# Mixture-of-experts FFN followed by a linear layer with gated low-rank adapters

A Trainium2 kernel in raw Bass, and a series of changes to it. Each change is traced through the code, then its result is given.

The first phase conditions the tokens, routes them over 64 experts, gathers up to 256 tokens per expert and adds the weighted expert results into `acc`; fp32 operands are split into a high and a low part and multiplied as three products. The second phase multiplies `W` into the base weight, the router and the adapter matrices, giving `MH` and `ML`, and then runs 32 token tiles through them. TensorE transposes and multiplies, ScalarE copies the high part out of PSUM, VectorE subtracts to get the low part, and the sync queue refills the six slots of `x1`. The tensors `WH`, `WL`, `BH` and `BL` are released before the later ones are allocated, so their bytes are reused. Work on different engines is ordered by counting semaphores such as `s_m`, `s_ml`, `s_xf`, `s_xl` and `s_lbl`.

## The inputs

The reference program's inputs, by name, type and shape:

~~~text
x: float32 [32, 128, 1024]
itok_B_1_198: int32 [32]
itok_B_0_6: int32 [32]
L0_cond_weights: float32 [200, 128, 128]
L0_ffn_gate_w: float32 [64, 1024]
L0_ffn_wg: float32 [64, 1024, 384]
L0_ffn_wu: float32 [64, 1024, 384]
L0_ffn_wd: float32 [64, 384, 1024]
L1_cond_W: float32 [1024, 1024]
L1_cond_A: float32 [8, 16, 1024]
L1_cond_Bm: float32 [8, 1024, 16]
L1_cond_scalings: float32 [8]
L1_ffn_base_w: float32 [1024, 1024]
L1_ffn_base_b: float32 [1024]
L1_ffn_router_w: float32 [8, 1024]
L1_ffn_router_b: float32 [8]
L1_ffn_lora_A: float32 [8, 1024, 16]
L1_ffn_lora_B: float32 [8, 16, 1024]
~~~

## The kernel

This version passes the check below. Parts that the changes do not touch are left out, as marked.

~~~python
from contextlib import ExitStack
import concourse.bass as bass
from concourse import mybir
F32 = mybir.dt.float32
F32R = mybir.dt.float32r
BF16 = mybir.dt.bfloat16
I32 = mybir.dt.int32
ALU = mybir.AluOpType
ACT = mybir.ActivationFunctionType
AX_X = mybir.AxisListType.X
P = 128
NB = 32
D = 1024
E = 64
I = 384
CAP = 256
TOK = NB * P
NA = 8
R = 16
NX = D + NA + NA * R
CG = [(0, 384), (384, 768), (768, NX)]
UN = 1536
NRAW = 4
NHL = 8
NY = 4
NS = 3
FILL = 4
ZMIN = -87.8
class Count:
    def __init__(self, eng, sem):
        self.eng, self.sem, self.n = eng, sem, 0
    def mark(self, ins):
        self.n += 1
        ins.then_inc(self.sem, 1)
        return self.n
    def link(self, ins):
        self.eng.wait_ge(self.sem, self.mark(ins))
def adaln_ffn_kernel(nc, x, cond, adap, w0, gate_w, wg, wu, wd, W, A, Bm, scal,
# ... lines 39 to 42 left out
    yd = nc.dram_tensor("yd", (TOK + 2 * P, D), F32, kind="Internal").ap()
    yd4 = yd.rearrange("t (f s) -> (t f) s", f=4)
    wdr = nc.dram_tensor("wdr", (TOK + 2 * P, E), F32, kind="Internal").ap()
    acc = nc.dram_tensor("accd", (TOK + 2 * P, D), F32, kind="Internal").ap()
    tab = nc.dram_tensor("tabd", (E * NB + 1, P), F32, kind="Internal").ap()
    tab_v = tab[0:E * NB, :].rearrange("(e i) t -> i e t", i=NB)
    with ExitStack() as ctx:
        def sb(name, shape, dt, stack=None):
            return (stack or ctx).enter_context(nc.sbuf_tensor(name, shape, dt))
        def sem(name):
            return ctx.enter_context(nc.semaphore(name))
        ps = ctx.enter_context(nc.psum_tensor("ps", [P, 8, 512], F32))
        def bank(b, a=0, z=512, p=P):
            return ps[0:p, b, a:z]
# ... lines 57 to 74 left out
        HR = sb("HR", [P, NHL, UN], F32R, moe)
        LR = sb("LR", [P, NHL, UN], F32R, moe)
# ... lines 77 to 108 left out
        XR = sb("XR", [P, 2, 4, 8, 32], F32, moe)
# ... lines 110 to 113 left out
        XH = sb("XH", [P, 2, 2, 8, P], F32R, moe)
        XL = sb("XL", [P, 2, 2, 8, P], F32R, moe)
        sil = sb("sil", [P, 2, I], F32, moe)
        prod = sb("prod", [P, 2, 3, P], F32, moe)
        hH = sb("hH", [P, 2, 3, P], F32R, moe)
        hL = sb("hL", [P, 2, 3, P], F32R, moe)
        G = sb("G", [P, 2, 2, P], F32, moe)
        Gj = sb("Gj", [P, 2, P], F32, moe)
        cnt = sb("cnt", [P, 2], F32, moe)
        ot = sb("ot", [P, 2, D], F32, moe)
        moe.close()
        x1 = sb("x1", [P, 6, D], F32)
        MH = sb("MH", [P, 9, NX], F32R)
        ML = sb("ML", [P, 9, NX], F32R)
        pre = ExitStack()
        WH = sb("WH", [P, 2, 8, P], F32R, pre)
        WL = sb("WL", [P, 2, 8, P], F32R, pre)
        BH = sb("BH", [P, 8, NX], F32R, pre)
        BL = sb("BL", [P, 8, NX], F32R, pre)
        pre.close()
        ar, lb = x1[:, 4, :], x1[:, 5, :]
        def wr(k):
            return x1[:, 2 + k % 2, :].rearrange("p (q d) -> p q d", q=8)
        xTH = sb("xTH", [P, 2, 8, 2 * P], F32R)
        xTL = sb("xTL", [P, 2, 8, 2 * P], F32R)
        ATH = sb("ATH", [P, 8, P], F32R)
        ATL = sb("ATL", [P, 8, P], F32R)
        lbH = sb("lbH", [P, D], F32R)
        lbL = sb("lbL", [P, D], F32R)
        bias = sb("bias", [P, D], F32)
        rb = sb("rb", [P, NA], F32)
        xaH = sb("xaH", [P, 2, 2 * P], F32R)
        xaL = sb("xaL", [P, 2, 2 * P], F32R)
        lg2 = sb("lg2", [P, NA], F32)
        mx2 = sb("mx2", [P, 1], F32)
        z2 = sb("z2", [P, 14], F32)
        t8 = sb("t8", [P, 8], F32)
        zr2 = sb("zr2", [P, 14], F32)
        e2 = sb("e2", [P, 2, NA], F32)
        g2 = sb("g2", [P, NA], F32)
        sm2 = sb("sm2", [P, 2], F32)
        gate = sb("gate", [P, NA], F32)
        mg = sb("mg", [P, P], F32)
        mgH = sb("mgH", [P, P], F32R)
        mgL = sb("mgL", [P, P], F32R)
        osb = sb("osb", [P, 3, D], F32)
        d_small, d_bc, d_gw, d_la = sem("d_small"), sem("d_bc"), sem("d_gw"), sem("d_la")
# ... lines 161 to 169 left out
        WG = [(b, b + 1) for b in range(4)] + [(b, b + 7) for b in range(4, NB, 7)]
# ... lines 171 to 173 left out
        s_Y, s_yr, s_T, s_yT, s_lg = sem("s_Y"), sem("s_yr"), sem("s_T"), sem("s_yT"), sem("s_lg")
        s_z, s_e, s_wy, s_mask, s_cum = sem("s_z"), sem("s_e"), sem("s_wy"), sem("s_mask"), sem("s_cum")
        s_cte, s_cb, s_idx = sem("s_cte"), sem("s_cb"), sem("s_idx")
        d_raw = [sem(f"d_raw{i}") for i in range(NRAW)]
        s_H, s_L, s_k, s_dn = sem("s_H"), sem("s_L"), sem("s_k"), sem("s_dn")
        s_f, s_fh, s_fl = sem("s_f"), sem("s_fh"), sem("s_fl")
        s_sl, s_hp, s_out, s_tok, s_wc = sem("s_sl"), sem("s_hp"), sem("s_out"), sem("s_tok"), sem("s_wc")
        d_g = [sem(f"d_g{i}") for i in range(2)]
        d_xg = [sem(f"d_xg{i}") for i in range(2)]
        d_wg = [sem(f"d_wg{i}") for i in range(2)]
        s_vt, s_vh, s_vl, s_i4, s_gwp = sem("s_vt"), sem("s_vh"), sem("s_vl"), sem("s_i4"), sem("s_gwp")
        d_sc = sem("d_sc")
        d_bw = [sem(f"d_bw{i}") for i in range(2)]
        d_wr = [sem(f"d_wr{i}") for i in range(2)]
        s_bf, s_bh, s_bl, s_wh, s_wl = sem("s_bf"), sem("s_bh"), sem("s_bl"), sem("s_wh"), sem("s_wl")
        s_m, s_mh, s_ml = sem("s_m"), sem("s_mh"), sem("s_ml")
        d_ab, d_bi = sem("d_ab"), sem("d_bi")
        d_x1 = [sem(f"d_x1{i}") for i in range(6)]
        d_o = [sem(f"d_o{i}") for i in range(3)]
        s_at, s_ath, s_atl, s_lbh, s_lbl = sem("s_at"), sem("s_ath"), sem("s_atl"), sem("s_lbh"), sem("s_lbl")
        s_xf, s_xh, s_xl = sem("s_xf"), sem("s_xh"), sem("s_xl")
        s_xa, s_xah, s_xal = sem("s_xa"), sem("s_xah"), sem("s_xal")
        s_mm, s_z2, s_e2, s_mg, s_mt, s_mth, s_mtl = [sem(n) for n in ("s_mm", "s_z2", "s_e2", "s_mg", "s_mt", "s_mth", "s_mtl")]
        s_lo, s_fin, s_pb, s_pad = sem("s_lo"), sem("s_fin"), sem("s_pb"), sem("s_pad")
        units, pos = [], {}
        def stream(kinds, e):
            for k in kinds:
                pos[(k, e)] = len(units)
                units.append((k, e))
        stream(["gA", "uA", "gB", "uB"], 0)
        for e in range(1, E):
# ... lines 205 to 207 left out
        def unit_src(n):
            k, e = units[n]
            h = 0 if k[1] == "A" else UN
            if k[0] == "d":
                v = wd[e].rearrange("(p j) h -> p (j h)", j=3)
            else:
                v = (wg if k[0] == "g" else wu)[e].rearrange("(p k) i -> p (k i)", k=8)
            return v[:, h:h + UN]
        def wait_retired(eng, n):
            k, e = units[n]
            if k[0] == "d":
                eng.wait_ge(s_dn, 4 * (e + 1))
            else:
                eng.wait_ge(s_k, 2 * e + (1 if k[1] == "A" else 2))
        BF = [6, 7, 0, 1, 2, 3, 4, 5]
        fq = {}
        for e in range(2):
            fq[("i", e)] = len(fq)
        for e in range(E):
            if e + 2 < E:
                fq[("i", e + 2)] = len(fq)
            for c in range(2):
                fq[("h", e, c)] = len(fq)
        def bcast(ap1, n):
            return ap1.rearrange("(a n) -> a n", a=1).to_broadcast([P, n])
        block = ctx.enter_context(nc.Block())
        @block.sync
        def _(eng):
# ... lines 236 to 241 left out
            def load_unit(n):
                if n >= NRAW:
                    eng.wait_ge(s_L, n - NRAW + 1)
                eng.dma_start(raw[:, n % NRAW, :], unit_src(n)).then_inc(d_raw[n % NRAW], 16)
# ... lines 246 to 266 left out
            def fill(n):
                i = rest[n]
                if n >= 2:
                    eng.wait_ge(d_ad[n % 2], 16 * (n // 2))
                eng.dma_start(acc[i * P:(i + 1) * P, :], x_r[i * P:(i + 1) * P, :]).then_inc(d_ad[n % 2], 16)
# ... lines 272 to 288 left out
            eng.wait_ge(s_L, len(units))
            eng.dma_start(x1[0:NA, 0, :], router_w).then_inc(d_bw[0], 16)
            eng.dma_start(x1[:, 1, :], base_w[0:P, :]).then_inc(d_bw[1], 16)
            def load_w(k):
                eng.dma_start(wr(k), W.rearrange("(q p) d -> p q d", p=P)[:, :, k * P:(k + 1) * P])\
                   .then_inc(d_wr[k % 2], 16)
            load_w(0)
            load_w(1)
            for j in range(1, 8):
                eng.wait_ge(s_bf, 1 + 2 * (j - 1))
                eng.dma_start(x1[:, (j + 1) % 2, :], base_w[j * P:(j + 1) * P, :]).then_inc(d_bw[(j + 1) % 2], 16)
            eng.dma_start(ar, A.rearrange("a r d -> (a r) d")).then_inc(d_ab, 16)
            eng.dma_start(lb, lora_B.rearrange("e r d -> (e r) d")).then_inc(d_ab, 16)
            for k in range(2, 8):
                eng.wait_ge(s_wl, k - 1)
                load_w(k)
            def load_x(t):
                eng.dma_start(x1[:, t % 6, :], acc[t * P:(t + 1) * P, :]).then_inc(d_x1[t % 6], 16)
            eng.wait_ge(d_sc, 32 * E)
            eng.wait_ge(s_bf, 17)
# ... lines 309 to 315 left out
            eng.dma_start(rb[:, :], bcast(router_b, NA)).then_inc(d_bi, 16)
            eng.wait_ge(s_at, 2)
            eng.wait_ge(s_lbl, 1)
            for t in range(4, NB + 6):
                if t >= 6:
                    eng.wait_ge(s_fin, 2 * (t - 5))
                    eng.dma_start(out_r[(t - 6) * P:(t - 5) * P, :], osb[:, t % 3, :]).then_inc(d_o[t % 3], 16)
                if t < NB:
                    eng.dma_start(x1[:, t % 6, :], acc[t * P:(t + 1) * P, :]).then_inc(d_x1[t % 6], 16)
            for s in range(3):
                eng.wait_ge(d_o[s], 16 * len(range(s, NB, 3)))
        @block.gpsimd
        def _(eng):
# ... lines 329 to 381 left out
            def gather_w(e):
                if e >= 2:
                    eng.wait_ge(s_wc, e - 1)
                else:
                    eng.wait_ge(d_wy, 16 * NB // 4)
                for c in range(2):
                    eng.indirect_dma_start(Wg[:, e % 2, c, :], None, wdr,
                                           bass.IndirectOffsetOnAxis(ap=toki[:, c * E + e:c * E + e + 1], axis=0))\
                       .then_inc(d_wg[e % 2], 16)
            def scatter(e):
                if e >= 1:
                    eng.wait_ge(d_sc, 32 * e)
                else:
                    for s in range(2):
                        eng.wait_ge(d_ad[s], 16 * ((4 - NS) * (NB // 4) // 2))
                for c in range(2):
                    eng.wait_ge(s_out, 4 * e + 2 * c + 2)
                    eng.indirect_dma_start(acc, bass.IndirectOffsetOnAxis(ap=toki[:, c * E + e:c * E + e + 1], axis=0),
                                           ot[:, c, :], None, compute_op=ALU.add).then_inc(d_sc, 16)
# ... lines 401 to 417 left out
            for t in range(NB):
                eng.wait_ge(d_x1[t % 6], 16 * (t // 6 + 1))
                eng.wait_ge(s_xf, 2 * (t + 1))
                eng.tensor_tensor(x1[:, t % 6, :], x1[:, t % 6, :], bias[:, :], ALU.add).then_inc(s_pb, 1)
        @block.tensor
        def _(eng):
            eng.wait_ge(s_cst, 1)
            eng.wait_ge(s_gwp, 1)
            for k in range(8):
                mm = eng.transpose(bank(4, k * E, (k + 1) * E), gwp[:, k * P:(k + 1) * P], ident[0:E, 0:E])
            mm.then_inc(s_gt, 1)
            def condition(i):
                g = wgroup[i]
                eng.wait_ge(d_w[g], 16 * (WG[g][1] - WG[g][0]))
                eng.wait_ge(d_x[i % 4], 16 * (i // 4 + 1))
                for h in range(2):
                    if i:
                        eng.wait_ge(s_yr, 2 * i - 1 + h)
                    eng.matmul(bank(h), wall[:, i % 16, :], xt[:, i % 4, h * 512:(h + 1) * 512],
                               start=True, stop=True).then_inc(s_Y, 1)
            def turn(i):
                eng.wait_ge(s_yr, 2 * i + 2)
                for f in range(2):
                    n = 2 * i + f
                    if n >= 2:
                        eng.wait_ge(s_yT, n - 1)
                    for q in range(4):
                        k = 4 * f + q
                        mm = eng.transpose(bank(2 + f, q * P, (q + 1) * P), yrow[:, i % NY, k * P:(k + 1) * P],
                                           ident[:, :])
                    mm.then_inc(s_T, 1)
            def logits(i):
                if i == 0:
                    eng.wait_ge(s_gte, 1)
                eng.wait_ge(s_yT, 2 * i + 2)
                if i >= 2:
                    eng.wait_ge(s_lgc, i - 1)
                for k in range(8):
                    mm = eng.matmul(bank(4 + i % 2, 0, E), yT[:, i % 2, k, :], gT[:, k, 0:E], start=(k == 0), stop=(k == 7))
                mm.then_inc(s_lg, 1)
            def counts(i):
                eng.wait_ge(s_mask, 2 * i + 2)
                if i >= 2:
                    eng.wait_ge(s_cte, i - 1)
                b = 6 + i % 2
                eng.matmul(bank(b, 0, P, E), mask[:, i % 4, :], tri[:, :], start=True, stop=(i == 0))
                if i:
                    eng.matmul(bank(b, 0, P, E), macc[:, (i - 1) % 4, :], ones[:, :], start=False, stop=True)
                eng.matmul(bank(b, P, P + E), ones[:, :], macc[:, i % 4, :], start=True, stop=True)\
                   .then_inc(s_cum, 1)
# ... lines 468 to 476 left out
            def repeat(e):
                q = fq[("i", e)]
                if q >= 2:
                    eng.wait_ge(s_fl, q - 1)
                else:
                    eng.wait_ge(s_cte, NB)
                eng.wait_ge(s_tok, 2 * e + 2)
                eng.matmul(bank(6 + q % 2, 0, 8), rep[:, :], tokq[:, e % 4, :], start=True, stop=True)\
                   .then_inc(s_f, 1)
            def turn_h(e, c):
                q = fq[("h", e, c)]
                eng.wait_ge(s_fl, q - 1)
                eng.wait_ge(s_hp, 2 * e + c + 1)
                for j in range(3):
                    mm = eng.transpose(bank(6 + q % 2, j * P, (j + 1) * P), prod[:, c, j, :], ident[:, :])
                mm.then_inc(s_f, 1)
            def up(e):
                if e >= 1:
# ... lines 495 to 499 left out
                for k, cs in order:
# ... lines 501 to 514 left out
                    if k in (3, 7) and cs[-1] == 1:
                        mm.then_inc(s_k, 1)
                    if k == (1 if e else 7) and cs[-1] == 1 and e + 2 < E:
                        repeat(e + 2)
            def down(e):
                eng.wait_ge(s_fl, fq[("h", e, 1)] + 1)
                eng.wait_ge(s_L, pos[("dB", e)] + 1)
                for c in range(2):
                    for h in range(2):
# ... lines 524 to 526 left out
                        for j in range(3):
# ... lines 528 to 530 left out
                            for m, (X, Wt) in enumerate([(hH, HR), (hL, HR), (hH, LR)]):
                                mm = eng.matmul(bank(4 + h), X[:, c, j, :], Wt[:, s, f:f + 512],
                                                start=(j == 0 and m == 0), stop=(j == 2 and m == 2))
                        mm.then_inc(s_dn, 1)
            repeat(0)
            repeat(1)
# ... lines 537 to 544 left out
            eng.wait_ge(s_fl, len(fq))
            eng.wait_ge(d_bw[0], 16)
            for q in range(8):
                mm = eng.transpose(bank(BF[0], q * NA, (q + 1) * NA), x1[0:NA, 0, q * P:(q + 1) * P],
                                   ident[0:NA, 0:NA])
            mm.then_inc(s_bf, 1)
            for j in range(8):
                s = (j + 1) % 2
                eng.wait_ge(d_bw[s], 16 * (1 + (j + 1) // 2 if s == 0 else j // 2 + 1))
                for f in range(2):
                    n = 1 + 2 * j + f
                    if n == 6:
                        eng.wait_ge(s_out, 4 * E)
                    if n >= 8:
                        eng.wait_ge(s_bl, n - 6)
                    for r in range(4):
                        q = 4 * f + r
                        mm = eng.transpose(bank(BF[n % 8], r * P, (r + 1) * P), x1[:, s, q * P:(q + 1) * P],
                                           ident[:, :])
                    mm.then_inc(s_bf, 1)
            eng.wait_ge(s_bl, 18)
            for k in range(9):
                eng.wait_ge(s_wl, k + 1)
                if k >= 2:
                    eng.wait_ge(s_ml, k - 1)
                b0 = 3 * (k % 2)
                for q in range(8):
                    for m, (X, Y) in enumerate([(WH, BH), (WH, BL), (WL, BH)]):
                        for g, (a, z) in enumerate(CG):
                            mm = eng.matmul(bank(b0 + g, 0, z - a), X[:, k % 2, q, :], Y[:, q, a:z],
                                            start=(q == 0 and m == 0), stop=(q == 7 and m == 2))
                mm.then_inc(s_m, 1)
            eng.wait_ge(d_ab, 32)
            for f in range(2):
                for r in range(4):
                    k = 4 * f + r
                    mm = eng.transpose(bank(6 + f, r * P, (r + 1) * P), ar[:, k * P:(k + 1) * P], ident[:, :])
                mm.then_inc(s_at, 1)
            def turn_t(t, f):
                n = 2 * t + f
                if f == 0:
                    eng.wait_ge(d_x1[t % 6], 16 * (t // 6 + 1))
                if n:
                    eng.wait_ge(s_xl, n)
                else:
                    eng.wait_ge(s_atl, 2)
                for r in range(4):
                    k = 4 * f + r
                    mm = eng.transpose(bank(6, r * P, (r + 1) * P), x1[:, t % 6, k * P:(k + 1) * P], ident[:, :])
                mm.then_inc(s_xf, 1)
            def adapter(g):
                eng.wait_ge(s_xl, 4 * (g + 1))
                if g:
                    eng.wait_ge(s_xal, 2 * g)
                    eng.wait_ge(s_mtl, 2 * g - 1)
                for k in range(8):
                    for m, (X, Y) in enumerate([(ATH, xTH), (ATH, xTL), (ATL, xTH)]):
                        mm = eng.matmul(bank(7, 0, 256), X[:, k, :], Y[:, g % 2, k, :],
                                        start=(k == 0 and m == 0), stop=(k == 7 and m == 2))
                mm.then_inc(s_xa, 1)
            def turn_m(t):
                eng.wait_ge(s_mg, t + 1)
                eng.wait_ge(s_xal, 2 * min((t + 1) // 2 + 1, NB // 2))
                if t:
                    eng.wait_ge(s_mtl, t)
                eng.transpose(bank(7, 256, 384), mg[:, :], ident[:, :]).then_inc(s_mt, 1)
            def lora(t):
                eng.wait_ge(s_mtl, t + 1)
                b0 = 3 * (t % 2)
                for m, (X, Y) in enumerate([(mgH, lbH), (mgH, lbL), (mgL, lbH)]):
                    for g, (a, z) in enumerate(CG):
                        z = min(z, D)
                        mm = eng.matmul(bank(b0 + g, 0, z - a), X[:, :], Y[:, a:z], start=False, stop=(m == 2),
                                        skip_group_check=True)
                mm.then_inc(s_lo, 1)
            for t in range(2):
                for f in range(2):
                    turn_t(t, f)
            adapter(0)
            for t in range(NB):
                g, o = t // 2, (t % 2) * P
                if t >= 2:
                    eng.wait_ge(s_fin, 2 * (t - 1))
                else:
                    eng.wait_ge(s_ml, 9)
                if t == 0:
                    eng.wait_ge(s_lbl, 1)
                b0 = 3 * (t % 2)
                for k in range(9):
                    if k == 8:
                        eng.wait_ge(s_xal, 2 * (g + 1))
                        ops = [(xaH[:, g % 2, o:o + P], MH), (xaH[:, g % 2, o:o + P], ML), (xaL[:, g % 2, o:o + P], MH)]
                    else:
                        xh, xl = xTH[:, g % 2, k, o:o + P], xTL[:, g % 2, k, o:o + P]
                        ops = [(xh, MH), (xh, ML), (xl, MH)]
                    for m, (X, Y) in enumerate(ops):
                        for n, (a, z) in enumerate(CG):
                            mm = eng.matmul(bank(b0 + n, 0, z - a), X, Y[:, k, a:z],
                                            start=(k == 0 and m == 0), stop=(k == 8 and m == 2))
                    if k == 8:
                        mm.then_inc(s_mm, 1)
                    if k in (2, 5) and t + 2 < NB:
                        turn_t(t + 2, (k - 2) // 3)
# ... lines 648 to 656 left out
        def _(eng):
            def evac_y(i):
                if i >= NY:
                    eng.wait_ge(d_ys[i % NY], 16 * (i // NY))
                    eng.wait_ge(s_T, 2 * (i - NY) + 2)
                for h in range(2):
                    eng.wait_ge(s_Y, 2 * i + h + 1)
                    eng.activation(yrow[:, i % NY, :].rearrange("q (f j a) -> q f a j", f=4, j=8)[:, 2 * h:2 * h + 2],
                                   bank(h).rearrange("q (f a j) -> q f a j", f=2, j=8), ACT.Copy).then_inc(s_yr, 1)
            def store_y(i):
                eng.wait_ge(s_yr, 2 * i + 2)
                eng.dma_start(yd[i * P:(i + 1) * P, :], yrow[:, i % NY, :]).then_inc(d_ys[i % NY], 16)
            def copy_l(i):
                eng.wait_ge(s_lg, i + 1)
                if i >= 4:
                    eng.wait_ge(s_z, i - 3)
                eng.activation(lgs[:, i % 4, :], bank(4 + i % 2, 0, E), ACT.Copy).then_inc(s_lgc, 1)
            def exps(i):
                eng.wait_ge(s_z, i + 1)
                eng.activation(eb[:, i % 4, :], zz[:, i % 4, :], ACT.Exp).then_inc(s_e, 1)
            def copy_c(i):
                eng.wait_ge(s_cum, i + 1)
                if i >= 4:
                    eng.wait_ge(d_ts[i % 4], 16 * (i // 4))
                    eng.wait_ge(s_cb, i - 3)
                eng.activation(ct[:, i % 4, :], bank(6 + i % 2, 0, P, E), ACT.Copy)
                eng.activation(cb[:, i % 4, :], bank(6 + i % 2, P, P + E), ACT.Copy).then_inc(s_cte, 1)
            def store_c(i):
                eng.wait_ge(s_cte, i + 1)
                eng.dma_start(tab_v[i], ct[:, i % 4, :]).then_inc(d_ts[i % 4], 16)
            def store_w(i):
                eng.wait_ge(s_wy, i + 1)
                a = i - 3
                eng.dma_start(wdr[a * P:(i + 1) * P, :].rearrange("(b q) e -> q b e", q=P),
                              wy[:, a:i + 1, :]).then_inc(d_wy, 16)
# ... lines 692 to 706 left out
            def split(k, e):
                n = pos[(k, e)]
                eng.wait_ge(d_raw[n % NRAW], 16 * (n // NRAW + 1))
                if n >= NHL:
                    wait_retired(eng, n - NHL)
                eng.activation(HR[:, n % NHL, :], raw[:, n % NRAW, :], ACT.Copy).then_inc(s_H, 1)
            def high_x(e, c):
                eng.wait_ge(s_vt, 2 * e + c + 1)
                eng.activation(XH[:, e % 2, c, :, :].rearrange("p j (q t) -> p q j t", q=4), XR[:, c, :, :, :],
                               ACT.Copy).then_inc(s_vh, 1)
            def high_h(e, c):
                q = fq[("h", e, c)]
                eng.wait_ge(s_f, q + 1)
                eng.activation(hH[:, c, :, :], bank(6 + q % 2, 0, I), ACT.Copy).then_inc(s_fh, 1)
            def silu(e, c):
                eng.wait_ge(s_k, 2 * e + 2)
                if e:
                    eng.wait_ge(s_hp, 2 * (e - 1) + c + 1)
                eng.activation(sil[:, c, :], bank(2 * c, 0, I), ACT.Silu).then_inc(s_sl, 1)
            def result(e, c, h):
                if e:
                    eng.wait_ge(d_sc, 32 * e)
                eng.wait_ge(s_wc, e + 1)
                eng.wait_ge(s_dn, 4 * e + 2 * c + h + 1)
                eng.activation(ot[:, c, h * 512:(h + 1) * 512], bank(4 + h), ACT.Copy,
                               scale=wcol[:, c * E + e:c * E + e + 1]).then_inc(s_out, 1)
# ... lines 733 to 761 left out
            def high_w(k):
                if k < 8:
                    eng.wait_ge(d_wr[k % 2], 16 * (k // 2 + 1))
                    src = wr(k)
                else:
                    src = bmR[:, :, :, :].rearrange("p q a r -> p q (a r)")
                if k >= 2:
                    eng.wait_ge(s_m, k - 1)
                eng.activation(WH[:, k % 2, :, :], src, ACT.Copy).then_inc(s_wh, 1)
            eng.activation(BH[:, :, D + NA:NX], laR[:, :, :, :].rearrange("p q a r -> p q (a r)"), ACT.Copy)\
               .then_inc(s_bh, 1)
            for n in range(17):
                eng.wait_ge(s_bf, n + 1)
                if n == 0:
                    eng.activation(BH[:, :, D:D + NA], bank(6, 0, 64).rearrange("p (q a) -> p q a", q=8), ACT.Copy)\
                       .then_inc(s_bh, 1)
                else:
                    j, f = divmod(n - 1, 2)
                    eng.activation(BH[:, 4 * f:4 * f + 4, j * P:(j + 1) * P],
                                   bank(BF[n % 8]).rearrange("p (q n) -> p q n", q=4), ACT.Copy).then_inc(s_bh, 1)
            def high_m(k):
                eng.wait_ge(s_m, k + 1)
                b0 = 3 * (k % 2)
                eng.activation(MH[:, k, 0:768].rearrange("p (g n) -> p g n", g=2), ps[:, b0:b0 + 2, 0:384], ACT.Copy)
                eng.activation(MH[:, k, 768:NX], bank(b0 + 2, 0, NX - 768), ACT.Copy).then_inc(s_mh, 1)
            high_w(0)
            high_w(1)
            for k in range(9):
                high_m(k)
                if k + 2 < 9:
                    high_w(k + 2)
            eng.wait_ge(d_ab, 32)
            eng.activation(lbH[:, :], lb, ACT.Copy).then_inc(s_lbh, 1)
            for f in range(2):
                eng.wait_ge(s_at, f + 1)
                eng.activation(ATH[:, 4 * f:4 * f + 4, :], bank(6 + f), ACT.Copy).then_inc(s_ath, 1)
            def high_t(t, f):
                eng.wait_ge(s_xf, 2 * t + f + 1)
                g, o = t // 2, (t % 2) * P
                eng.activation(xTH[:, g % 2, 4 * f:4 * f + 4, o:o + P], bank(6).rearrange("p (k n) -> p k n", k=4),
                               ACT.Copy).then_inc(s_xh, 1)
            def high_a(g):
                eng.wait_ge(s_xa, g + 1)
                for o in range(2):
                    b = 2 * g + o
                    eng.activation(xaH[:, g % 2, o * P:(o + 1) * P], bank(7, o * P, (o + 1) * P), ACT.Copy,
                                   scale=mk[:, b:b + 1]).then_inc(s_xah, 1)
            def exp2(t):
                eng.wait_ge(s_z2, t + 1)
                if t >= 2:
                    eng.wait_ge(s_mg, t - 1)
                eng.activation(e2[:, t % 2, :], z2[:, 0:NA], ACT.Exp).then_inc(s_e2, 1)
            def high_g(t):
                eng.wait_ge(s_mt, t + 1)
                if t:
                    eng.wait_ge(s_lo, t)
                eng.activation(mgH[:, :], bank(7, 256, 384), ACT.Copy).then_inc(s_mth, 1)
            for t in range(2):
                for f in range(2):
                    high_t(t, f)
            high_a(0)
            for t in range(NB):
                if t:
                    exp2(t - 1)
                if t + 2 < NB:
                    high_t(t + 2, 0)
                if t:
                    high_g(t - 1)
                if t + 2 < NB:
                    high_t(t + 2, 1)
                if t % 2 and t + 1 < NB:
                    high_a(t // 2 + 1)
            exp2(NB - 1)
            high_g(NB - 1)
        @block.vector
        def _(eng):
# ... lines 838 to 850 left out
            for f in range(4):
                mm = eng.tensor_copy(gwp.rearrange("e (f j a) -> e f j a", f=4, j=8)[:, f],
                                     gw.rearrange("e (f a j) -> e f j a", f=4, j=8)[:, f])
            mm.then_inc(s_gwp, 1)
            eng.wait_ge(s_gt, 1)
            eng.tensor_copy(gT[:, :, 0:E], bank(4).rearrange("p (k e) -> p k e", k=8)).then_inc(s_gte, 1)
# ... lines 857 to 860 left out
            def evac_t(i, f):
                eng.wait_ge(s_T, 2 * i + f + 1)
                if i >= 2:
                    eng.wait_ge(s_lg, i - 1)
                eng.tensor_copy(yT[:, i % 2, 4 * f:4 * f + 4, :], bank(2 + f)).then_inc(s_yT, 1)
            seen = {}
            def top(i):
                eng.wait_ge(s_lgc, i + 1)
                seen["m", i] = ch.mark(eng.max(m8[:, i % 4, :], lgs[:, i % 4, :]))
            def shift(i):
                eng.wait_ge(s_dv, seen["m", i])
                b = i % 4
                eng.tensor_scalar(z8[:, b, :], m8[:, b, :], m8[:, b, 0:1], ZMIN, ALU.subtract, ALU.max)
                eng.tensor_scalar(zz[:, b, :], lgs[:, b, :], m8[:, b, 0:1], ZMIN, ALU.subtract, ALU.max)\
                   .then_inc(s_z, 1)
            def choose(i):
                eng.wait_ge(s_z, i + 1)
                b = i % 4
                seen["r", i] = ch.mark(eng.match_replace(zr[:, b, :], z8[:, b, :], zz[:, b, :], 1.0))
# ... lines 880 to 891 left out
            def weigh(i):
                b = i % 4
                eng.wait_ge(s_e, i + 1)
                seen["w", i] = ch.mark(eng.scalar_tensor_tensor(
                    wm[:, b, :], zr[:, b, :], 0.5, eb[:, b, :], ALU.is_ge, ALU.mult, accum_out=sm[:, b:b + 1]))
            def invert(i):
                eng.wait_ge(s_dv, seen["w", i])
                b = i % 4
                seen["c", i] = ch.mark(eng.reciprocal(rc[:, b:b + 1], sm[:, b:b + 1]))
            def share(i):
                eng.wait_ge(s_dv, seen["c", i])
                b = i % 4
                eng.tensor_scalar(wy[:, i, :], wm[:, b, :], rc[:, b:b + 1], None, ALU.mult).then_inc(s_wy, 1)
            def tiles(i):
                eng.wait_ge(s_cte, i + 1)
                if i:
                    eng.wait_ge(s_cb, i)
                eng.scalar_tensor_tensor(tacc[:, 0, :], cb[:, i % 4, :], slot[:, 0:1], tacc[:, 0, :],
                                         ALU.is_le, ALU.add)
                eng.scalar_tensor_tensor(tacc[:, 1, :], cb[:, i % 4, :], slot[:, 1:2], tacc[:, 1, :],
                                         ALU.is_le, ALU.add).then_inc(s_cb, 1)
# ... lines 913 to 939 left out
            def split(k, e):
                n = pos[(k, e)]
                eng.wait_ge(s_H, n + 1)
                eng.tensor_tensor(LR[:, n % NHL, :], raw[:, n % NRAW, :], HR[:, n % NHL, :].bitcast(F32),
                                  ALU.subtract).then_inc(s_L, 1)
            def turn_x(e, c):
                eng.wait_ge(d_xg[c], 64 * (e + 1))
                if e:
                    eng.wait_ge(s_vl, 2 * (e - 1) + c + 1)
                eng.transpose(XR[:, c, :, :, :].rearrange("p q j t -> p (q j t)"),
                              Xg[:, c, :, :].rearrange("p q s -> p (q s)")).then_inc(s_vt, 1)
            def low_x(e, c):
                eng.wait_ge(s_vh, 2 * e + c + 1)
                eng.tensor_tensor(XL[:, e % 2, c, :, :].rearrange("p j (q t) -> p q j t", q=4), XR[:, c, :, :, :],
                                  XH[:, e % 2, c, :, :].rearrange("p j (q t) -> p q j t", q=4).bitcast(F32),
                                  ALU.subtract).then_inc(s_vl, 1)
            def index(e):
                q = fq[("i", e)]
                eng.wait_ge(s_f, q + 1)
                eng.tensor_scalar(idx4[:, e % 4, :], bank(6 + q % 2, 0, 8), 4.0, f4[:, 0:1], ALU.mult, ALU.add)\
                   .then_inc(s_i4, 1)
                eng.wait_ge(s_i4, e + 1)
                eng.engine_nop().then_inc(s_fl, 1)
            def low_h(e, c):
                q = fq[("h", e, c)]
                eng.wait_ge(s_fh, 2 * e + c + 1)
                eng.tensor_tensor(hL[:, c, :, :].rearrange("p k n -> p (k n)"), bank(6 + q % 2, 0, I),
                                  hH[:, c, :, :].rearrange("p k n -> p (k n)").bitcast(F32),
                                  ALU.subtract).then_inc(s_fl, 1)
            def product(e, c):
                eng.wait_ge(s_sl, 2 * e + c + 1)
                if e:
                    eng.wait_ge(s_f, fq[("h", e - 1, c)] + 1)
                eng.tensor_tensor(prod[:, c, :, :].rearrange("q j p -> q p j"),
                                  sil[:, c, :].rearrange("q (p j) -> q p j", j=3),
                                  bank(2 * c + 1, 0, I).rearrange("q (p j) -> q p j", j=3),
                                  ALU.mult).then_inc(s_hp, 1)
# ... lines 977 to 991 left out
            def column(e):
                eng.wait_ge(d_wg[e % 2], 32 * (e // 2 + 1))
                eng.tensor_copy(wcol[:, :].rearrange("p (c e) -> p c e", c=2)[:, :, e], Wg[:, e % 2, :, e])\
                   .then_inc(s_wc, 1)
# ... lines 996 to 1036 left out
            eng.wait_ge(s_bh, 1)
            eng.tensor_tensor(BL[:, :, D + NA:NX], laR[:, :, :, :].rearrange("p q a r -> p q (a r)"),
                              BH[:, :, D + NA:NX].bitcast(F32), ALU.subtract).then_inc(s_bl, 1)
            for n in range(17):
                eng.wait_ge(s_bh, n + 2)
                if n == 0:
                    ins = eng.tensor_tensor(BL[:, :, D:D + NA], bank(6, 0, 64).rearrange("p (q a) -> p q a", q=8),
                                            BH[:, :, D:D + NA].bitcast(F32), ALU.subtract)
                else:
                    j, f = divmod(n - 1, 2)
                    a = (slice(None), slice(4 * f, 4 * f + 4), slice(j * P, (j + 1) * P))
                    ins = eng.tensor_tensor(BL[a], bank(BF[n % 8]).rearrange("p (q n) -> p q n", q=4),
                                            BH[a].bitcast(F32), ALU.subtract)
                ins.then_inc(s_bl, 1)
            def low_w(k):
                eng.wait_ge(s_wh, k + 1)
                src = wr(k) if k < 8 else bmR[:, :, :, :].rearrange("p q a r -> p q (a r)")
                eng.tensor_tensor(WL[:, k % 2, :, :], src, WH[:, k % 2, :, :].bitcast(F32), ALU.subtract)\
                   .then_inc(s_wl, 1)
            def low_m(k):
                eng.wait_ge(s_mh, k + 1)
                b0 = 3 * (k % 2)
                eng.tensor_tensor(ML[:, k, 0:768].rearrange("p (g n) -> p g n", g=2), ps[:, b0:b0 + 2, 0:384],
                                  MH[:, k, 0:768].rearrange("p (g n) -> p g n", g=2).bitcast(F32), ALU.subtract)
                eng.tensor_tensor(ML[:, k, 768:NX], bank(b0 + 2, 0, NX - 768), MH[:, k, 768:NX].bitcast(F32),
                                  ALU.subtract).then_inc(s_ml, 1)
            low_w(0)
            low_w(1)
            for k in range(9):
                low_m(k)
                if k + 2 < 9:
                    low_w(k + 2)
            eng.wait_ge(s_lbh, 1)
            eng.tensor_tensor(lbL[:, :], lb, lbH[:, :].bitcast(F32), ALU.subtract).then_inc(s_lbl, 1)
            eng.memset(z2[:, 8:14], 1e30).then_inc(s_pad, 1)
            for f in range(2):
                eng.wait_ge(s_ath, f + 1)
                eng.tensor_tensor(ATL[:, 4 * f:4 * f + 4, :].rearrange("p k n -> p (k n)"), bank(6 + f),
                                  ATH[:, 4 * f:4 * f + 4, :].rearrange("p k n -> p (k n)").bitcast(F32),
                                  ALU.subtract).then_inc(s_atl, 1)
            def low_t(t, f):
                eng.wait_ge(s_xh, 2 * t + f + 1)
                g, o = t // 2, (t % 2) * P
                a = (slice(None), g % 2, slice(4 * f, 4 * f + 4), slice(o, o + P))
                eng.tensor_tensor(xTL[a], bank(6).rearrange("p (k n) -> p k n", k=4), xTH[a].bitcast(F32),
                                  ALU.subtract).then_inc(s_xl, 1)
            def low_a(g):
                for o in range(2):
                    b = 2 * g + o
                    eng.wait_ge(s_xah, 2 * g + 2)
                    a = (slice(None), g % 2, slice(o * P, (o + 1) * P))
                    eng.scalar_tensor_tensor(xaL[a], bank(7, o * P, (o + 1) * P), mk[:, b:b + 1], xaH[a].bitcast(F32),
                                             ALU.mult, ALU.subtract).then_inc(s_xal, 1)
            def gate_of(t):
                b2 = 3 * (t % 2) + 2
                eng.wait_ge(s_mm, t + 1)
                if t == 0:
                    eng.wait_ge(d_bi, 32)
# ... lines 1095 to 1097 left out
                if t:
                    eng.wait_ge(s_e2, t)
                ch.link(eng.tensor_scalar(z2[:, 0:NA], lg2[:, :], mx2[:, 0:1], ZMIN, ALU.subtract, ALU.max))
                eng.engine_nop().then_inc(s_z2, 1)
                ch.link(eng.max(t8[:, :], z2[:, :]))
# ... lines 1103 to 1113 left out
            def low_g(t):
                eng.wait_ge(s_mth, t + 1)
                eng.tensor_tensor(mgL[:, :], bank(7, 256, 384), mgH[:, :].bitcast(F32), ALU.subtract)\
                   .then_inc(s_mtl, 1)
            def final(t):
                b0, s = 3 * (t % 2), t % 6
                eng.wait_ge(s_lo, t + 1)
                eng.wait_ge(s_pb, t + 1)
                if t >= 3:
                    eng.wait_ge(d_o[t % 3], 16 * (t // 3))
                eng.tensor_tensor(osb[:, t % 3, 0:768].rearrange("p (g n) -> p g n", g=2), ps[:, b0:b0 + 2, 0:384],
                                  x1[:, s, 0:768].rearrange("p (g n) -> p g n", g=2), ALU.add).then_inc(s_fin, 1)
                eng.tensor_tensor(osb[:, t % 3, 768:D], bank(b0 + 2, 0, 256), x1[:, s, 768:D],
                                  ALU.add).then_inc(s_fin, 1)
            for t in range(2):
                for f in range(2):
                    low_t(t, f)
            low_a(0)
            for t in range(NB):
                if t:
                    gate_of(t - 1)
                if t + 2 < NB:
                    low_t(t + 2, 0)
                if t:
                    low_g(t - 1)
                if t + 2 < NB:
                    low_t(t + 2, 1)
                if t:
                    final(t - 1)
                if t % 2 and t + 1 < NB:
# ... lines 1144 to 1147 left out
_INS = ["x", "itok_B_1_198", "itok_B_0_6", "L0_cond_weights", "L0_ffn_gate_w", "L0_ffn_wg", "L0_ffn_wu", "L0_ffn_wd",
        "L1_cond_W", "L1_cond_A", "L1_cond_Bm", "L1_cond_scalings", "L1_ffn_base_w", "L1_ffn_base_b",
        "L1_ffn_router_w", "L1_ffn_router_b", "L1_ffn_lora_A", "L1_ffn_lora_B"]
def kernel(**inputs):
# ... lines 1152 to 1157 left out
    for name in _INS:
        a = _np.ascontiguousarray(inputs[name])
        arrays[f"in_{name}"] = a
        args.append(nc.dram_tensor(f"in_{name}", a.shape, _mybir.dt.from_np(a.dtype), kind="ExternalInput").ap())
    o = nc.dram_tensor("out_0", (32, 128, 1024), _mybir.dt.float32, kind="ExternalOutput").ap()
    adaln_ffn_kernel(nc, *args, o)
    r = _run(nc, [arrays], core_ids=[0])
    return r.results[0]["out_0"]
~~~

## The check

Each version is built for the chip and then run in the instruction-level simulator with its race detector on. The run must end, and the outputs must be finite and agree with the reference within bounds. A version can fail by a data race (a PSUM bank conflict among them), a semaphore race, a deadlock, NaN or inf, wrong values, a read of memory that it has not written, or a refusal by the build. The simulator fills memory that was never written with NaN and refuses most reads of bytes that still belong to an earlier tile.

## Change 1, to the kernel above

~~~diff
--- before.py
+++ after.py
@@ -220,6 +220,7 @@
             else:
                 eng.wait_ge(s_k, 2 * e + (1 if k[1] == "A" else 2))
         BF = [6, 7, 0, 1, 2, 3, 4, 5]
+        TB = [3, 4, 5, 6]
         fq = {}
         for e in range(2):
             fq[("i", e)] = len(fq)
@@ -567,6 +568,13 @@
                 eng.wait_ge(s_wl, k + 1)
                 if k >= 2:
                     eng.wait_ge(s_ml, k - 1)
+                if k == 8:
+                    eng.wait_ge(d_ab, 32)
+                    for f in range(2):
+                        for r in range(4):
+                            q = 4 * f + r
+                            mm = eng.transpose(bank(6 + f, r * P, (r + 1) * P), ar[:, q * P:(q + 1) * P], ident[:, :])
+                        mm.then_inc(s_at, 1)
                 b0 = 3 * (k % 2)
                 for q in range(8):
                     for m, (X, Y) in enumerate([(WH, BH), (WH, BL), (WL, BH)]):
@@ -574,29 +582,28 @@
                             mm = eng.matmul(bank(b0 + g, 0, z - a), X[:, k % 2, q, :], Y[:, q, a:z],
                                             start=(q == 0 and m == 0), stop=(q == 7 and m == 2))
                 mm.then_inc(s_m, 1)
-            eng.wait_ge(d_ab, 32)
-            for f in range(2):
-                for r in range(4):
-                    k = 4 * f + r
-                    mm = eng.transpose(bank(6 + f, r * P, (r + 1) * P), ar[:, k * P:(k + 1) * P], ident[:, :])
-                mm.then_inc(s_at, 1)
             def turn_t(t, f):
                 n = 2 * t + f
                 if f == 0:
                     eng.wait_ge(d_x1[t % 6], 16 * (t // 6 + 1))
-                if n:
+                if n == 3:
+                    eng.wait_ge(s_atl, 1)
+                elif n > 3:
                     eng.wait_ge(s_xl, n)
                 else:
-                    eng.wait_ge(s_atl, 2)
+                    eng.wait_ge(s_ml, 8)
                 for r in range(4):
                     k = 4 * f + r
-                    mm = eng.transpose(bank(6, r * P, (r + 1) * P), x1[:, t % 6, k * P:(k + 1) * P], ident[:, :])
+                    mm = eng.transpose(bank(TB[min(n, 3)], r * P, (r + 1) * P), x1[:, t % 6, k * P:(k + 1) * P],
+                                       ident[:, :])
                 mm.then_inc(s_xf, 1)
             def adapter(g):
                 eng.wait_ge(s_xl, 4 * (g + 1))
                 if g:
                     eng.wait_ge(s_xal, 2 * g)
                     eng.wait_ge(s_mtl, 2 * g - 1)
+                else:
+                    eng.wait_ge(s_atl, 2)
                 for k in range(8):
                     for m, (X, Y) in enumerate([(ATH, xTH), (ATH, xTL), (ATL, xTH)]):
                         mm = eng.matmul(bank(7, 0, 256), X[:, k, :], Y[:, g % 2, k, :],
@@ -791,14 +798,14 @@
                 if k + 2 < 9:
                     high_w(k + 2)
             eng.wait_ge(d_ab, 32)
-            eng.activation(lbH[:, :], lb, ACT.Copy).then_inc(s_lbh, 1)
             for f in range(2):
                 eng.wait_ge(s_at, f + 1)
                 eng.activation(ATH[:, 4 * f:4 * f + 4, :], bank(6 + f), ACT.Copy).then_inc(s_ath, 1)
             def high_t(t, f):
                 eng.wait_ge(s_xf, 2 * t + f + 1)
                 g, o = t // 2, (t % 2) * P
-                eng.activation(xTH[:, g % 2, 4 * f:4 * f + 4, o:o + P], bank(6).rearrange("p (k n) -> p k n", k=4),
+                eng.activation(xTH[:, g % 2, 4 * f:4 * f + 4, o:o + P],
+                               bank(TB[min(2 * t + f, 3)]).rearrange("p (k n) -> p k n", k=4),
                                ACT.Copy).then_inc(s_xh, 1)
             def high_a(g):
                 eng.wait_ge(s_xa, g + 1)
@@ -819,6 +826,7 @@
             for t in range(2):
                 for f in range(2):
                     high_t(t, f)
+            eng.activation(lbH[:, :], lb, ACT.Copy).then_inc(s_lbh, 1)
             high_a(0)
             for t in range(NB):
                 if t:
@@ -1066,8 +1074,6 @@
                 low_m(k)
                 if k + 2 < 9:
                     low_w(k + 2)
-            eng.wait_ge(s_lbh, 1)
-            eng.tensor_tensor(lbL[:, :], lb, lbH[:, :].bitcast(F32), ALU.subtract).then_inc(s_lbl, 1)
             eng.memset(z2[:, 8:14], 1e30).then_inc(s_pad, 1)
             for f in range(2):
                 eng.wait_ge(s_ath, f + 1)
@@ -1078,8 +1084,8 @@
                 eng.wait_ge(s_xh, 2 * t + f + 1)
                 g, o = t // 2, (t % 2) * P
                 a = (slice(None), g % 2, slice(4 * f, 4 * f + 4), slice(o, o + P))
-                eng.tensor_tensor(xTL[a], bank(6).rearrange("p (k n) -> p k n", k=4), xTH[a].bitcast(F32),
-                                  ALU.subtract).then_inc(s_xl, 1)
+                eng.tensor_tensor(xTL[a], bank(TB[min(2 * t + f, 3)]).rearrange("p (k n) -> p k n", k=4),
+                                  xTH[a].bitcast(F32), ALU.subtract).then_inc(s_xl, 1)
             def low_a(g):
                 for o in range(2):
                     b = 2 * g + o
@@ -1128,6 +1134,8 @@
             for t in range(2):
                 for f in range(2):
                     low_t(t, f)
+            eng.wait_ge(s_lbh, 1)
+            eng.tensor_tensor(lbL[:, :], lb, lbH[:, :].bitcast(F32), ALU.subtract).then_inc(s_lbl, 1)
             low_a(0)
             for t in range(NB):
                 if t:
~~~

The change transposes `ar` before the last product of the `W` loop, spreads the first four `turn_t` outputs over the banks in `TB`, and makes `lbH` and `lbL` after those tiles. Two things are to be checked: whether the `s_ml`, `s_atl` and `s_xl` waits free each bank before `turn_t` and `adapter` write it, and whether `s_lbh` and `s_lbl` still order every use of `lb`, `lbH` and `lbL`.

Odd steps of the `W` loop write banks 3 to 5, the last at k = 7. `low_m(7)` brings `s_ml` to 8 after `s_mh` at 8, so both readers are done when `turn_t` writes banks 3, 4 and 5 at n = 0, 1, 2. The `ar` transposes enter banks 6 and 7 behind `s_bl` at 18. At n = 3 bank 6 waits for `s_atl` at 1, its `ATL` read, which follows `s_ath` at 1; n > 3 waits for `s_xl` at n, the split of half n - 1 in that bank. `adapter(0)` waits for `s_atl` at 2 and `s_xl` at 4, which frees bank 7, and banks 3 to 5 for the t = 1 products behind it.

ScalarE copies `lb` with `d_ab` at 32, VectorE subtracts behind `s_lbh` at 1, and `s_lbl` becomes 1. The refill of slot 5 and TensorE's t = 0 step, hence every `lora`, wait for that. The four `turn_t` calls it depends on precede TensorE's `s_lbl` wait and read tiles 0 and 1; the sync loop behind its own `s_lbl` wait starts at tile 4.

Verdict: it passes the check.

Result: the version passed the check.

## Change 2, to the kernel above

~~~diff
--- before.py
+++ after.py
@@ -819,6 +819,7 @@
             for t in range(2):
                 for f in range(2):
                     high_t(t, f)
+            eng.activation(lbH[:, :], lb, ACT.Copy).then_inc(s_lbh, 1)
             high_a(0)
             for t in range(NB):
                 if t:
~~~

The change adds a second ScalarE copy of `lb` into `lbH`, after the first four `high_t` calls, and keeps the first copy. Two things are to be checked: whether the second write of `lbH` is ordered against the VectorE subtraction and the `lora` matmuls that read `lbH`, and whether `lb` in slot 5 of `x1` is refilled by the sync queue only after that copy has read it.

VectorE subtracts into `lbL` behind `eng.wait_ge(s_lbh, 1)`, ahead of its `low_t` calls. The second copy follows `high_t(1, 1)`, which waits for `s_xf` at 4. TensorE posts that after waiting for `s_xl` at 3, and VectorE posts that after the subtraction. `lora(0)` waits for `s_mtl` at 1, which needs `high_g(0)`, and ScalarE runs that after the second copy. The accesses of `lbH` are ordered.

`lb` is `x1[:, 5, :]`. The sync queue passes `eng.wait_ge(s_at, 2)` and `eng.wait_ge(s_lbl, 1)`. The two `ar` transposes sets supply 2, and the subtraction released by the first copy supplies 1, so neither count involves the second copy. At t = 4 and t = 5 the branch `if t >= 6:` is skipped, and the load at t = 5 writes slot 5 with no further wait.

The second copy reads slot 5 without a wait on `d_x1[5]`, and the load waits for no second `s_lbh`. The read and the DMA write of the same bytes are unordered, and a copy that follows the load fills `lbH` with token rows instead of adapter weights.

Verdict: it fails with a data race.

Result: the version failed with a data race.

~~~text
RaceCondition: Single-core race (core 0)
READ(x1) without proper synchronization with prior op WRITE(x1) that updates d_x15 to 16, but this READ only waited on d_x15 >= 0. The prior op is SDMA packets on HWDGE queue of SP (qSPDynamicHW) engines 0,1,2,3,4,5,6,7,8,9,10,11,12,13,14,15 (#520 on engine 0).
Prior Instruction I-1056 :  SP DMACopy out=[dt.float32@x1_set+5120:[[6144, 128], [1, 1024]]] in=[dt.float32@accd_set+655360:[[1024, 128], [1, 1024]]] queue=qSPDynamicHW mode=Copy oob_is_err=True cce_op=AluOpType.bypass single_packet=False ant_dge_precooked=True  update:S[d_x15]+=16
Current Instruction I-24000 : ACT Activation out=[dt.float32r@lbH_set:[[1024, 128], [1, 1024]]] in=[dt.float32@x1_set+5120:[[6144, 128], [1, 1024]], 0, 1, 0] func=ActivationFunctionType.Copy  update:S[s_lbh]++1
~~~

## Change 3, on top of change 1

~~~diff
--- before.py
+++ after.py
@@ -568,13 +568,6 @@
                 eng.wait_ge(s_wl, k + 1)
                 if k >= 2:
                     eng.wait_ge(s_ml, k - 1)
-                if k == 8:
-                    eng.wait_ge(d_ab, 32)
-                    for f in range(2):
-                        for r in range(4):
-                            q = 4 * f + r
-                            mm = eng.transpose(bank(6 + f, r * P, (r + 1) * P), ar[:, q * P:(q + 1) * P], ident[:, :])
-                        mm.then_inc(s_at, 1)
                 b0 = 3 * (k % 2)
                 for q in range(8):
                     for m, (X, Y) in enumerate([(WH, BH), (WH, BL), (WL, BH)]):
@@ -582,6 +575,12 @@
                             mm = eng.matmul(bank(b0 + g, 0, z - a), X[:, k % 2, q, :], Y[:, q, a:z],
                                             start=(q == 0 and m == 0), stop=(q == 7 and m == 2))
                 mm.then_inc(s_m, 1)
+            eng.wait_ge(d_ab, 32)
+            for f in range(2):
+                for r in range(4):
+                    k = 4 * f + r
+                    mm = eng.transpose(bank(6 + f, r * P, (r + 1) * P), ar[:, k * P:(k + 1) * P], ident[:, :])
+                mm.then_inc(s_at, 1)
             def turn_t(t, f):
                 n = 2 * t + f
                 if f == 0:
~~~

The change moves the transposes of `ar` from the start of the `k == 8` step to after the `W` loop, leaving the `TB` banks and later waits as they are. Two things are to be checked: whether banks 6 and 7 are free when the moved transposes write them, and whether the `s_atl` waits in `turn_t` and `adapter` still keep their writes behind the `ATH` and `ATL` reads.

Banks 6 and 7 were last written by the `base_w` transposes at n = 16 and n = 9. Before the `W` loop TensorE waits for `s_bl` at 18, which is 1 + 17 subtractions, each behind its ScalarE copy through `s_bh`. The loop itself writes only banks 0 to 2 and 3 to 5. The moved transposes therefore find both banks read. Their operand `ar` is covered by `d_ab` at 32; the sync queue issues `ar` and `lb` after `s_bf` at 13, ahead of its `s_wl` waits.

`s_at` reaches 2 before the first `turn_t`. ScalarE copies bank `6 + f` behind `s_at` at f + 1, and VectorE subtracts behind `s_ath` at f + 1 and posts `s_atl`. `turn_t` at n = 0, 1, 2 writes banks 3, 4, 5 behind `s_ml` at 8. The first later write of bank 6 is n = 3, behind `s_atl` at 1; the first of bank 7 is `adapter(0)`, behind `s_atl` at 2. Both increments need nothing that TensorE posts after the moved transposes, so no circle arises, and slot 4 is refilled only after `s_at` at 2.

Verdict: it passes the check.

Result: the version passed the check.
